# A change to a kernel

A Trainium2 kernel in Tile. Each change is traced through the code before it is run; then its result is given, and at the end why.

## The inputs

The reference program's inputs, by name, type and shape:

~~~text
L0_attn_x: float32 [16, 256, 256]
L0_attn_wq: float32 [256, 256]
L0_attn_wk: float32 [64, 256]
L0_attn_wv: float32 [64, 256]
L0_attn_wo: float32 [256, 256]
L0_ffn_Wr: float32 [8, 256]
L0_ffn_Wg: float32 [8, 256, 128]
L0_ffn_Wu: float32 [8, 256, 128]
L0_ffn_Wd: float32 [8, 128, 256]
L0_ffn_Wg_s: float32 [256, 128]
L0_ffn_Wu_s: float32 [256, 128]
L0_ffn_Wd_s: float32 [128, 256]
L1_attn_qkv_w: float32 [3072, 256]
L1_attn_g_w: float32 [2048, 256]
L1_attn_b_w: float32 [16, 256]
L1_attn_gk_w: float32 [16, 256]
L1_attn_conv_w: float32 [3072, 4]
L1_attn_out_norm_w: float32 [128]
L1_attn_o_w: float32 [256, 2048]
L1_ffn_lut: float32 [16]
L1_ffn_gate_idx: int32 [688, 256]
L1_ffn_up_idx: int32 [688, 256]
L1_ffn_down_idx: int32 [256, 688]
~~~

## The kernel

This version passes the check below. Parts that the changes do not touch are left out, as marked.

~~~python
from contextlib import ExitStack
from itertools import cycle
import numpy as np
import concourse.bass as bass
import concourse.tile as tile
from concourse import mybir
from concourse._compat import with_exitstack
F32 = mybir.dt.float32
I32 = mybir.dt.int32
U8 = mybir.dt.uint8
F16 = mybir.dt.float16
BF16 = mybir.dt.bfloat16
# ... lines 13 to 15 left out
AX = mybir.AxisListType
PSUM = bass.MemoryType.PSUM
DRAM = bass.MemoryType.DRAM
P = 128
B, S, D = 16, 256, 256
NT = B * S // P
NSB = NT // 4
# ... lines 23 to 25 left out
NE, INTER0 = 8, 128
H1, KV1, DK = 16, 4, 128
G = H1 // KV1
LEVELS = (2, 4, 8, 16, 32)
XS = 2.0**12
WS, NS, OS, HS = 2.0**13, 2.0**10, 20.0, 0.5
PS0_BUFS = {"s": 3, "m": 3, "e": 1, "y": 1}
PS0_ROLE = {"s": "s", "t": "s", "p": "m", "n": "e", "v": "m", "o": "m", "r": "s", "e": "e", "y": "y", "l": "m", "g": "m"}
PS_BUFS = {"pr": 2, "fr": 3, "bk": 3}
# ... lines 35 to 37 left out
def bcast(ap, axis, n):
    shape = list(ap.shape)
    shape.insert(axis, n)
    return ap.unsqueeze(axis).to_broadcast(shape)
def weave(*parts):
    turns = sorted((lo + (hi - lo) * (k + 0.5) / n, at, g) for at, (g, n, lo, hi) in enumerate((*x, 0, 1)[:4] if len(x) == 2 else x for x in parts) if g is not None for k in range(n))
    for _, _, g in turns:
        next(g, None)
@with_exitstack
def kernel_body(ctx: ExitStack, tc: tile.TileContext, a, out):
    nc = tc.nc
    PE, ACT, DVE, POOL = nc.tensor, nc.scalar, nc.vector, nc.gpsimd
    persist = ctx.enter_context(tc.tile_pool(name="persist", bufs=1))
    dram = ctx.enter_context(tc.tile_pool(name="scratch", bufs=1, space=DRAM))
    psum = None
    ident = persist.tile([P, P], F32, tag="ident", name="ident")
    nc.sync.dma_start(out=ident, in_=a["ident"])
# ... lines 55 to 59 left out
        )
    load_x(slice(0, 2))
    neghalf = persist.tile([P, 16], F32, tag="neghalf", name="neghalf")
    POOL.memset(neghalf, -0.5)
    def rsqrt_(t, n):
        POOL.tensor_tensor(t, t, neghalf[:, :n], ALU.pow)
    identh = persist.tile([P, P], F16, tag="identh", name="identh")
    DVE.tensor_copy(identh, ident)
    def normed(pool, name, tiles, xn, scale):
# ... lines 69 to 75 stand in the diff
        DVE.tensor_scalar(rs, mv[:, :n, 1], EPS, None, ALU.add)
# ... lines 77 to 84 stand in the diff
    def three(ps, l, r):
        todo = [(c, m, n) for c in range(2) for m, n in ((0, 0), (0, 1), (1, 0))]
        for k, (c, m, n) in enumerate(todo):
            PE.matmul(ps, lhsT=l[m][:, c], rhs=r[n][:, c], start=k == 0, stop=k == len(todo) - 1)
    def normed_pair(pool, tiles, tag, bufs, bank, dt=F32R, scale=1):
        n, nm = len(tiles), f"{tag}_{tiles[0]}"
        xn = pool.tile([P, n, D], F32, tag="ln_xn", name=f"xn_{nm}", bufs=1)
        normed(pool, nm, tiles, [xn[:, i] for i in range(n)], scale)
        pair = [pool.tile([P, 2, n * P], dt, tag=f"{tag}{m}", name=f"{tag}{m}_{nm}", bufs=bufs) for m in range(2)]
        cs = 4 // n
        for c0 in range(0, 2, cs):
            pt = bank(f"xnp_{nm}_{c0}").rearrange("p (c t) -> p c t", c=cs)
            for c in range(cs):
                for i in range(n):
                    PE.transpose(pt[:, c, i * P : (i + 1) * P], xn[:, i, (c0 + c) * P : (c0 + c + 1) * P], ident)
            halve([t[:, c0 : c0 + cs] for t in pair], pt)
        return pair
    ones = persist.tile([P, P], F32, tag="ones", name="ones")
    POOL.memset(ones, 1.0)
    def greatest_of(p, bank, ts, name, sizes=()):
        n = len(ts)
        m = p.tile([P, n], F32, tag="mx", name=f"mx_{name}", bufs=2)
        for k, parts in enumerate(ts):
            mk = p.tile([P, len(parts)], F32, tag=f"mk{k}", name=f"mk_{name}_{k}", bufs=2)
            for l, t in enumerate(parts):
                t = t("max")
                DVE.tensor_reduce(mk[:, l : l + 1], t, AX.XY if len(t.shape) == 3 else AX.X, ALU.max, apply_absolute_value=True)
                yield
            DVE.tensor_reduce(m[:, k : k + 1], mk, AX.X, ALU.max)
# ... lines 114 to 116 left out
        PE.transpose(pm[:n, :P], m, ident)
        mt = p.tile([n, 1], F32, tag="mt", name=f"mt_{name}", bufs=2)
        DVE.tensor_reduce(mt, pm[:n, :P], AX.X, ALU.max)
        diag = p.tile([n, n], F32, tag="diag", name=f"diag_{name}", bufs=2)
        DVE.tensor_scalar(diag, ident[:n, :n], mt[:, 0:1], None, ALU.mult)
        pb = bank(f"pb_{name}")
        PE.matmul(pb[:, :n], lhsT=ones[:n, :], rhs=diag, start=True, stop=True)
# ... lines 124 to 126 left out
    def scales(p, most, name, bufs=2):
        n = most.shape[-1]
        up, down = (p.tile([P, n], F32, tag=f"{k}_{name[:2]}", name=f"{k}_{name}", bufs=bufs) for k in ("up", "down"))
        DVE.reciprocal(up, most)
        DVE.tensor_scalar(up, up, WS, None, ALU.mult)
        DVE.tensor_scalar(down, most, 1.0 / (WS * NS), None, ALU.mult)
        return up, down
    def split(pair, t, scale):
        ACT.activation(pair[0], t, AF.Copy, scale=scale)
        DVE.scalar_tensor_tensor(pair[1], t, scale, pair[0], ALU.mult, ALU.subtract)
# ... lines 137 to 140 left out
            except StopIteration as e:
                return e.value
    wl = {k: dram.tile([cols, rows], F32, tag=f"wl_{k}", name=f"wl_{k}") for k, rows, cols in LOOKED_UP}
    def lookups(pool, bank):
        R, L = P // NLUT, 688
        def small(n, shape, dt=F32):
            return pool.tile([P] + shape, dt, tag=f"lk_{n}", name=f"lk_{n}", bufs=1)
        lut, value, entry, rest = small("lut", [1]), small("value", [1]), small("entry", [R]), small("rest", [R])
# ... lines 149 to 160 stand in the diff
            flat[name] = dram.tile([P, 2 * L], BF16, tag=f"ix_{name}", name=f"ix_{name}")
            src = a[name].rearrange("(p m) -> p m", p=P)
            for at in range(0, 2 * L, L):
                ix = pool.tile([P, L], I32, tag="lk_w", name=f"ix_{name}_{at}", bufs=1)
                xb = pool.tile([P, L], BF16, tag="lk_o", name=f"xb_{name}_{at}")
                nc.sync.dma_start(out=ix, in_=src[:, at : at + L])
                POOL.tensor_copy(xb, ix)
                nc.sync.dma_start(out=flat[name][:, at : at + L], in_=xb)
                yield
        for name, rows, cols in LOOKED_UP:
            n = rows // R
            for c in range(0, cols, P):
                m = min(P, cols - c)
                src = flat[name].rearrange("p m -> (p m)")[c * rows : (c + m) * rows].rearrange("(r m) -> r m", r=R)
                w = pool.tile([P, L], F32, tag="lk_w", name=f"lk_w_{name}_{c}", bufs=1)[:m, :rows].rearrange("p (r n) -> p r n", r=R)
                step = L // m
                for k0 in range(0, n, step):
                    ks = min(step, n - k0)
                    xb = pool.tile([P, L], BF16, tag="lk_x", name=f"xr_{name}_{c}_{k0}")[:, : ks * m]
# ... lines 180 to 189 stand in the diff
    onw, onw_size, most_conv = (persist.tile([P, 1], F32, tag=n, name=n) for n in ("onw", "onw_size", "most_conv"))
    beta = persist.tile([P, NT, H1], F32, tag="beta", name="beta")
    xd = [[dram.tile([P, 2, 512], F16, tag=f"xd{s}_{n}", name=f"xd{s}_{n}") for n in range(2)] for s in range(NSB)]
    al_d, dc_d = (dram.tile([NT, H1, P], F32, tag=n, name=n) for n in ("al_d", "dc_d"))
    ws = {}
    halves = lambda k, cols=slice(None): [a[k][c * P : (c + 1) * P, cols] for c in range(2)]
    def weights(j, p, one, stage):
        home = persist if j % 2 == 0 else p
        tile = lambda name, shape, dt=F32: home.tile([P] + shape, dt, tag=name, name=f"{name}_{j}", bufs=1)
        sources = lambda name, srcs: [lambda use, n=n, src=src: stage(f"{name}_{use}_{n}", src) for n, src in enumerate(srcs)]
        wqkv = [tile(f"wqkv{n}", [2, (G + 2) * P], F16) for n in range(2)]
        blocks = [(slice(G * j * P, G * (j + 1) * P), slice(0, G * P))]
        blocks += [(slice(at * P, (at + 1) * P), slice(to * P, (to + 1) * P)) for at, to in ((H1 + j, G), (H1 + KV1 + j, G + 1))]
        parts = sources(f"q{j}", [t for cols, _ in blocks for t in halves("qkvT", cols)])
        most = yield from greatest_of(p, one, [parts], f"q_{j}")
        up, down = scales(home, most, f"q_{j}", 1)
        for n, part in enumerate(parts):
            split([w[:, n % 2, blocks[n // 2][1]] for w in wqkv], part("split"), up[:, 0:1])
            yield
        cv = tile("cv", [G + 2, 4])
        for n, (at, to, m) in enumerate(((G * j, 0, G), (H1 + j, G, 1), (H1 + KV1 + j, G + 1, 1))):
            DVE.tensor_scalar(cv[:, to : to + m, :], conv[:, at : at + m, :], down[:, 0:1], None, ALU.mult)
        sv = tile("sv", [2])
        DVE.tensor_tensor(sv[:, 0:1], most[:, 0:1], most_conv, ALU.mult)
        DVE.tensor_scalar(sv[:, 0:1], sv[:, 0:1], 1e-12, 1e12, ALU.max, ALU.min)
        DVE.reciprocal(sv[:, 0:1], sv[:, 0:1])
        DVE.tensor_tensor(sv[:, 1:2], sv[:, 0:1], sv[:, 0:1], ALU.mult)
        DVE.tensor_scalar(sv[:, 1:2], sv[:, 1:2], DK * EPS, None, ALU.mult)
        ws[j] = dict(wqkv=wqkv, cv=cv, sv=sv)
        wg = [tile(f"wga{n}", [2, G * P], F16) for n in range(2)]
        wo = [tile(f"woa{n}", [G, D], F16) for n in range(2)]
        parts = sources(f"g{j}", halves("gT", slice(G * j * P, G * (j + 1) * P)) + [a["oT"][(G * j + h) * P : (G * j + h + 1) * P, :] for h in range(G)])
        most = yield from greatest_of(p, one, [parts[:2], parts[2:]], f"g_{j}", [(1, onw_size)])
        up, down = scales(home, most, f"g_{j}", 1)
        out = tile("outs", [3])
        DVE.tensor_tensor(out[:, 2:3], up[:, 1:2], onw, ALU.mult)
        for n, part in enumerate(parts):
            if n < 2:
                split([w[:, n] for w in wg], part("split"), up[:, 0:1])
            else:
                split([w[:, n - 2] for w in wo], part("split"), out[:, 2:3])
            yield
        DVE.tensor_scalar(out[:, 0:1], up[:, 0:1], OS / WS, None, ALU.mult)
        DVE.scalar_tensor_tensor(out[:, 1:2], down[:, 1:2], NS / OS, most[:, 0:1], ALU.mult, ALU.mult)
        ws[j].update(wg=wg, wo=wo, gdown=down, out=out)
    def gates(p, one):
        nc.sync.dma_start(out=conv, in_=a["conv"].rearrange("(n p) k -> p n k", p=P))
        nc.sync.dma_start(out=onw, in_=a["onw"].unsqueeze(1))
        DVE.scalar_tensor_tensor(onw_size, onw, -1.0, onw, ALU.mult, ALU.max)
        st = p.tile([P, 2, 2 * H1], F32, tag="ga", name="st_bgk", bufs=1)
        nc.sync.dma_start(out=st, in_=a["bgkT"].rearrange("(c p) n -> p c n", p=P))
        most = yield from greatest_of(p, one, [[lambda use: st], [lambda use: conv]], "bg")
        up, down = scales(p, most, "bg", 1)
# ... lines 243 to 259 stand in the diff
            DVE.tensor_scalar(l, e, 1.0, None, ALU.add)
            DVE.tensor_scalar(bt, z[:, :, :H1], 0.0, None, ALU.is_ge)
            DVE.tensor_tensor(bt, bt, e[:, :, :H1], ALU.max)
            DVE.reciprocal(l[:, :, :H1], l[:, :, :H1])
# ... lines 264 to 280 stand in the diff
        wpool = l0.enter_context(tc.tile_pool(name="w0", bufs=1))
        p = l0.enter_context(tc.tile_pool(name="a", bufs=2))
        def bank(name, tag, dt=F32):
            return psum.tile([P, 512 if dt == F32 else 1024], dt, tag=PS0_ROLE[tag], name=name, bufs=PS0_BUFS[PS0_ROLE[tag]])
        def load(name, shape, src, queue=nc.scalar):
            t = wpool.tile(list(shape), F32, tag=name, name=f"w_{name}")
            queue.dma_start(out=t, in_=src)
            return t
        def load_pair(name, shape, srcs):
            pair = [wpool.tile([P] + list(shape), F32R, tag=f"{name}{m}", name=f"w_{name}{m}") for m in range(2)]
            for n, (at, src) in enumerate(srcs):
                hi, lo = (at(t) for t in pair)
                st = p.tile([P, 512], F32, tag="e32", name=f"st_{name}_{n}", bufs=3)
                st = st[:, : hi.shape[1] * hi.shape[2]].rearrange("p (c n) -> p c n", c=hi.shape[1])
                nc.sync.dma_start(out=st, in_=src)
                halve((hi, lo), st)
            return pair
# ... lines 298 to 300 left out
        cos_t, sin_t, cosk_t, sink_t = (load(k, [P, S], a[k], nc.sync) for k in ("cos", "sin", "cosk", "sink"))
        mb = []
        for n in ("cmask", "cmaskT"):
            st = p.tile([P, P], F32, tag="t1", name=f"st_{n}", bufs=1)
            nc.sync.dma_start(out=st, in_=a[n])
            mb.append(wpool.tile([P, P], BF16, tag=n, name=f"w_{n}"))
            DVE.tensor_copy(mb[-1], st)
        identb = wpool.tile([P, P], BF16, tag="identb", name="identb")
        DVE.tensor_copy(identb, ident)
        Qt, Kt, V, qd, kd = [], [], [], [], []
        zero, one_ = (p.tile([P, S], BF16, tag=n, name=n, bufs=1) for n in ("zero", "one"))
        POOL.memset(zero, 0.0)
        POOL.memset(one_, 1.0)
        for n in range(3):
            Qt.append(wpool.tile([P, 4, 4, 2, P], BF16, tag=f"Qt{n}", name=f"Qt{n}"))
            Kt.append(wpool.tile([P, 2, 4, S], BF16, tag=f"Kt{n}", name=f"Kt{n}"))
# ... lines 317 to 321 left out
            qd.append(dram.tile([51, 2, 16 * S], BF16, tag=f"qd{n}", name=f"qd{n}"))
            kd.append(dram.tile([6, 8, 2, 2, 4 * S], BF16, tag=f"kd{n}", name=f"kd{n}"))
            nc.sync.dma_start(out=qd[n][48:].rearrange("n f (h t) -> (n f h) t", t=S), in_=zero[:96])
        for n in range(4):
            V.append(wpool.tile([P, 2, KV0, 25], BF16, tag=f"V{n}", name=f"V{n}"))
            POOL.memset(V[n][:, :, :, 0:1], 1.0)
        def prepare(b):
            if b + 1 < B:
                load_x(slice(2 * b + 2, 2 * b + 4))
            xT = normed_pair(p, range(2 * b, 2 * b + 2), "xT1", 1, lambda n: bank(n, "p"))
# ... lines 332 to 353 left out
            parts = both.bitcast(BF16).rearrange("p (m n t) -> p m n t", m=3, n=3)
# ... lines 355 to 380 left out
        def greatest(b):
# ... lines 382 to 388 left out
            nm = p.tile([P, 2, 32], F32, tag="nm", name=f"nm_{b}")
            for g in range(KV0):
                g2, half = g // 2, g % 2
                at = 16 * half + 4 * g2
# ... lines 393 to 398 left out
                for r2 in (0, 2):
# ... lines 400 to 403 left out
                    DVE.tensor_reduce(nm[:, 1, at + r2 : at + r2 + 2], ps, AX.X, ALU.max, negate=True)
                    yield
            np_ = p.tile([P, 2, 3, 32], BF16, tag="np", name=f"np_{b}", bufs=1)
            rest = p.tile([P, 2, 32], F32, tag="nr", name=f"nr_{b}", bufs=1)
            DVE.tensor_copy(np_[:, :, 0], nm)
            DVE.tensor_tensor(rest, nm, np_[:, :, 0], ALU.subtract)
            DVE.tensor_copy(np_[:, :, 1], rest)
            DVE.tensor_tensor(np_[:, :, 2], rest, np_[:, :, 1], ALU.subtract)
# ... lines 412 to 414 left out
            nt = p.tile([96, S], BF16, tag="nt", name=f"nt_{b}", bufs=1)
            DVE.tensor_copy(nt, pt[:96, :S])
            nd = dram.tile([96, S], BF16, tag="nd", name=f"nd_{b}", bufs=2)
# ... lines 418 to 422 left out
        def attention(b):
            qt, kt, v = Qt[b % 3], Kt[b % 3], V[b % 4]
            on = p.tile([P, 2, D], F32, tag="on", name=f"on_{b}", bufs=1)
            def weights(g):
                g2, half = g // 2, g % 2
                eh, el = [], []
                for n, (k, i) in enumerate(((0, 0), (0, 1), (1, 1))):
                    ps = bank(f"t_{b}_{g}_{n}", "t").rearrange("p (r q) -> p r q", r=4)
                    PE.matmul(ps, lhsT=kt[:, half, g2, k * P : (k + 1) * P], rhs=qt[:, g2, :, i, :], start=True, stop=k != i)
                    if k == i:
                        PE.matmul(ps, lhsT=identb, rhs=bcast(mb[1], 1, 4), start=False, stop=True)
                    e32 = p.tile([P, 4, P], F32, tag="e32", name=f"e32_{b}_{g}_{n}", bufs=3)
                    ACT.activation(e32, ps, AF.Exp, scale=SC0)
                    for name, es in (("eh", eh), ("el", el)):
                        es.append(p.tile([P, 4, P], F16, tag=name, name=f"{name}_{b}_{g}_{n}", bufs=5))
                    ACT.activation(eh[n], ps, AF.Exp, scale=SC0)
# ... lines 439 to 463 stand in the diff
            pt = bank(f"oT_{b}", "o")
            for i in range(2):
                for c in range(2):
                    PE.transpose(pt[:, c * S + i * P : c * S + (i + 1) * P], on[:, i, c * P : (c + 1) * P], ident)
            halve([t.rearrange("p c t -> p (c t)") for t in oT], pt)
            yield
            py = bank(f"y_{b}", "o").rearrange("p (i n) -> p i n", i=2)
            for i in range(2):
                three(py[:, i, :], [t[:, :, i * P : (i + 1) * P] for t in oT], wo)
# ... lines 473 to 502 stand in the diff
            DVE.tensor_tensor(d, top[1], top[0], ALU.subtract)
            ACT.activation(d, d, AF.Exp, scale=experts_down[0][:, 3:4])
            DVE.tensor_scalar(w1, d, 1.0, None, ALU.add)
# ... lines 506 to 527 stand in the diff
            last = b == B - 1
            y = bank(f"ye_{b}", "v" if last else "y").rearrange("p (i n) -> p i n", i=2)
            order = [NE] + list(range(NE))
            def up(e):
                if e < NE:
                    cb = p.tile([P, S], F32, tag="cb", name=f"cb_{b}_{e}", bufs=2)
                    nc.sync.dma_start(out=cb, in_=bcast(comb[e], 0, P))
                pgu = bank(f"pgu_{b}_{e}", "s" if last else "e").rearrange("p (n t) -> p n t", n=2)
                for n, w in enumerate((wg, wu)):
                    three(pgu[:, n], [t[:, e] for t in w], xT)
                h = p.tile([P, S], F32, tag="h", name=f"h_{b}_{e}")
# ... lines 539 to 549 stand in the diff
                for i in range(2):
                    for k, (m, n) in enumerate(((0, 0), (0, 1), (1, 0))):
                        PE.matmul(
                            y[:, i], lhsT=pair[m][:, i * P : (i + 1) * P], rhs=wd[n][:, e, :],
                            start=e == order[0] and i == k == 0, stop=e == order[-1] and i == 1 and k == 2)
            h = yield from up(order[0])
            for n, e in enumerate(order):
                nxt = (yield from up(order[n + 1])) if n < NE else None
                down(e, h)
                h = nxt
                yield
            xs = x[:, 2 * b : 2 * b + 2, :]
            DVE.scalar_tensor_tensor(xs, y, y_down[:, 0:1], xs, ALU.mult, ALU.add)
            yield
        wo = load_pair("wo", [2, D], [(whole, cpn(a["woT"]))])
        iota8 = load("iota8", [P, NE], a["iota8"].unsqueeze(0).to_broadcast([P, NE]))
        def pieces(name, rearr):
            def bring(src):
                def stage(use):
                    t = p.tile([P, 512], F32, tag="e32", name=f"st_{name}_{use}_{src.offset}", bufs=3)
                    t = t[:, : src.shape[1] * src.shape[2]].rearrange("p (c n) -> p c n", c=src.shape[1])
                    nc.sync.dma_start(out=t, in_=src)
                    return t
                return stage
            return [bring(rearr(a[name][e : e + 2])) for e in range(0, NE, 2)] + [bring(rearr(a[f"{name}_s"].unsqueeze(0)))]
        srcs = [pieces(n, lambda t: t.rearrange("e (c p) n -> p (e c) n", p=P)) for n in ("wg", "wu")]
        srcs.append(pieces("wd", lambda t: t.rearrange("e p n -> p e n")))
        wr32 = load("wr32", [P, 2, NE], cpn(a["wrT"]), nc.sync)
        half_down, y_down = (wpool.tile([P, 1], F32, tag=n, name=n) for n in ("half_down", "y_down"))
        experts_down = []
        def pair_of(name, shape):
            return [wpool.tile([P] + shape, F16, tag=f"{name}{m}", name=f"w_{name}{m}") for m in range(2)]
        wg, wu, wd, wr = pair_of("wg", [NE + 1, 2, INTER0]), pair_of("wu", [NE + 1, 2, INTER0]), pair_of("wd", [NE + 1, D]), pair_of("wr", [2, NE])
        def expert_weights():
            most = yield from greatest_of(p, lambda n: bank(n, "r"), srcs + [[lambda use: wr32]], "experts")
            up_, down = scales(wpool, most, "experts", 1)
            experts_down.append(down)
            DVE.tensor_scalar(half_down, down[:, 0:1], 0.5, None, ALU.mult)
            DVE.tensor_tensor(y_down, most[:, 0:1], most[:, 1:2], ALU.mult)
            DVE.scalar_tensor_tensor(y_down, y_down, 1.0 / (HS * WS), most[:, 2:3], ALU.mult, ALU.mult)
            split(wr, wr32, up_[:, 3:4])
            for n in (NE // 2, *range(NE // 2)):
                for k, w in enumerate((wg, wu, wd)):
                    at = [t[:, 2 * n : min(2 * n + 2, NE + 1)] for t in w]
                    split(at if k == 2 else [t.rearrange("p e c n -> p (e c) n") for t in at], srcs[k][n]("split"), up_[:, k : k + 1])
                    yield
# ... lines 596 to 612 stand in the diff
        wpool = l3.enter_context(tc.tile_pool(name="w3", bufs=1))
        p = l3.enter_context(tc.tile_pool(name="c", bufs=2))
        NF, tags = len(FC), {"g": 2, "u": 2, "y": 2, "t": 2}
        def bank(name, tag):
            return psum.tile([P, 512], F32, tag=tag, name=name, bufs=tags[tag])
        def pairs(name, shape):
            return [wpool.tile([P] + shape, F32R, tag=f"{name}{m}", name=f"{name}{m}") for m in range(2)]
        wg1, wu1, wd1 = pairs("wg1", [2, NF * P]), pairs("wu1", [2, NF * P]), pairs("wd1", [NF, D])
        for pair, k in ((wg1, "gidx"), (wu1, "uidx")):
            for c in range(2):
# ... lines 623 to 625 left out
                halve([w[:, c] for w in pair], t)
        t = p.tile([P, NF, D], F32, tag="std", name="std", bufs=1)
        POOL.memset(t[:, NF - 1, :], 0.0)
        for n, (r0, rows) in enumerate(FC):
            nc.sync.dma_start(out=t[:rows, n, :], in_=wl["didx"][r0 : r0 + rows, :])
        halve(wd1, t)
        def up(s, xT, h):
            for n in range(NF):
                pg, pu = bank(f"fg_{s}_{n}", "g"), bank(f"fu_{s}_{n}", "u")
                for ps, w in ((pg, wg1), (pu, wu1)):
                    three(ps, [t[:, :, n * P : (n + 1) * P] for t in w], xT)
# ... lines 637 to 639 left out
                ACT.copy(h[0][:, n, :], sg)
                POOL.tensor_tensor(h[1][:, n, :], sg, h[0][:, n, :].bitcast(F32), ALU.subtract)
                yield
        def down(s, h):
            y = p.tile([P, 4, D], F32, tag="y", name=f"y_{s}")
            for i2 in range(2):
                py = bank(f"fy_{s}_{i2}", "y").rearrange("p (i n) -> p i n", i=2)
                for i in range(2):
                    at = slice((2 * i2 + i) * P, (2 * i2 + i + 1) * P)
                    todo = [(n, m, o) for n in range(NF) for m, o in ((0, 0), (0, 1), (1, 0))]
# ... lines 650 to 657 left out
        xT, last = ahead(0), None
        for s in range(NSB):
# ... lines 660 to 662 left out
            xT = ahead(s + 1) if s + 1 < NSB else None
            last = down(s, h)
        for _ in last:
# ... lines 666 to 670 left out
def gated_delta(tc, ctx, a, x, ident, identh, ones, psum, made, ws, weights, rsqrt_):
    nc = tc.nc
    PE, ACT, DVE, POOL = nc.tensor, nc.scalar, nc.vector, nc.gpsimd
    xd, al_d, dc_d, beta = made
    wp = ctx.enter_context(tc.tile_pool(name="w2", bufs=1))
    p = ctx.enter_context(tc.tile_pool(name="b", bufs=2))
    def bank(name, tag, dt=F32):
        return psum.tile([P, 512 if dt == F32 else 1024], dt, tag=tag, name=name, bufs=PS_BUFS[tag])
    one = lambda name: bank(name, "pr")
    def const(name, shape=(P, P), dt=F32):
# ... lines 681 to 698 left out
    def three(ps, w, wcols, xs, xcols, flip=False):
        todo = [(c, m, n) for c in range(2) for m, n in ((0, 0), (0, 1), (1, 0))]
        for k, (c, m, n) in enumerate(todo):
            l, r = w[m][:, c, wcols], xs[n][:, c, xcols]
            PE.matmul(ps, lhsT=r if flip else l, rhs=l if flip else r, start=k == 0, stop=k == len(todo) - 1)
    def project(s, j, xT, w, r):
        nm = f"{s}_{j}"
        eq = p.tile([P, 4, G], F32, tag="eq", name=f"eq_{nm}", bufs=3)
# ... lines 707 to 765 left out
        r.update(eq=eq)
        yield
    def decays(s, j, b, r):
        nm, hs = f"{s}_{j}_{b}", slice(G * j, G * j + G)
# ... lines 770 to 783 left out
    def front(s, j, b, pr, r):
        nm, A = f"{s}_{j}_{b}", r["A"]
# ... lines 786 to 807 left out
        X = p.tile([P, G, P, 2], F16, tag="X", name=f"X_{nm}")
# ... lines 809 to 811 left out
        for s_ in LEVELS:
            even = lambda t: t.rearrange("p h (n two e) c -> p h n two e c", two=2, e=s_)[:, :, :, 0]
            py = bank(f"Y_{nm}_{s_}", "fr").rearrange("p (c h n) -> p c h n", c=2, h=G)
            pz = bank(f"Z_{nm}_{s_}", "fr").rearrange("p (h n c) -> p h n c", c=2, h=G)
# ... lines 816 to 837 left out
        py = bank(f"Y_{nm}_64", "fr").rearrange("p (c h n) -> p c h n", c=2, h=G)
# ... lines 839 to 842 left out
        ACT.activation(Y, py, AF.Copy, scale=XS**-2)
# ... lines 844 to 849 left out
        pz = bank(f"Z_{nm}_64", "fr").rearrange("p (c h n) -> p c h n", c=2, h=G)
# ... lines 851 to 855 left out
        for c in range(2):
            pa = bank(f"qk_{nm}_{c}", "fr").rearrange("p (h t) -> p h t", h=G)
# ... lines 858 to 861 left out
    def back(s, j, b, pr, xT, w, r):
        nm = f"{s}_{j}_{b}"
# ... lines 864 to 899 left out
            DVE.scalar_tensor_tensor(f[:, c], f[:, c], 1.0 / DK, pr["eq"][:, 2 * b + c, :], ALU.mult, ALU.add)
# ... lines 901 to 905 left out
        def gated(c, O):
# ... lines 907 to 910 left out
            pair = half("gh", F16), half("gl", F16)
# ... lines 912 to 914 left out
        def add(c, pair):
            py = bank(f"y_{nm}_{c}", "bk")[:, :D]
            todo = [(h, m, n) for h in range(G) for m, n in ((0, 0), (0, 1), (1, 0))]
# ... lines 918 to 935 left out
        ks = ps("ks")
        per_head(lambda h: PE.matmul(ks[:, h, :], lhsT=kd[:, h, :], rhs=S0[:, h, :], start=True, stop=True))
        R, Rh = half("R"), half("Rh", F16)
# ... lines 939 to 953 left out
        pair = gated(0, O0)
# ... lines 955 to 958 left out
        pair = gated(1, O1)
# ... lines 960 to 964 left out
    xTs, prs, rs = {}, {}, {}
    def stage(name, src):
# ... lines 967 to 976 left out
    def unit(make, *more):
        def of(i):
            n, b = units[i]
            s, j = steps[n]
            yield from make(s, j, b, *[m[n] for m in more], *([ws[j]] if make is back else []), rs.setdefault(i, {}))
# ... lines 982 to 984 left out
    at = lambda i, lo, hi: (i + lo, i + hi)
# ... lines 986 to 1053 left out
~~~

## The check

Each version is built for the chip and then run in the instruction-level simulator with its race detector on. The run must end, and the outputs must be finite and agree with the reference within bounds. A version can fail by a data race, a semaphore race, a deadlock, NaN or inf, wrong values, a read of memory that it has not written, or a refusal by the build. The simulator fills memory that was never written with NaN and refuses most reads of bytes that still belong to an earlier tile. Tile gives a tile its slot at its first write; tiles of one tag take their slots in the order in which the code first writes them, while other ready work may be reordered; a deadlock over slots is found when the kernel is built. The race detector takes semaphore waits and drains, with what follows from them, as order. Queue order serves between TensorE's matmuls and transposes, except in the row-tile case below; on another engine it does not order a compute instruction's write after an earlier compute instruction's read, whatever the distance. It also counts as data races, when nothing orders them, two engines on one PSUM bank and 32-partition quadrant, reads included; two matmuls from different row tiles of one tiling mode into one bank and quadrant; and two Pool instructions in which different Q7 cores both read or both write the same 16 partitions, the cores being counted from each operand's start partition. A wait on an engine's compute instruction covers its earlier compute instructions. Most reads of SBUF or PSUM bytes last written under another tensor's name are refused, padding included.

## Change 1, to the kernel above

~~~diff
--- before.py
+++ after.py
@@ -69,7 +69,7 @@
         n = len(tiles)
         st = pool.tile([P, 4, 6], F32, tag="ln_st", name=f"st_{name}", bufs=2)
         mv = pool.tile([P, 4, 2], F32, tag="ln_mv", name=f"mv_{name}", bufs=2)
-        rs = pool.tile([P, 4], F32, tag="ln_rs", name=f"rs_{name}", bufs=2)[:, :n]
+        rs, shift = (pool.tile([P, 4], F32, tag=f"ln_{k}", name=f"{k}_{name}", bufs=2)[:, :n] for k in ("rs", "shift"))
         for i, t in enumerate(tiles):
             DVE.bn_stats(st[:, i, :], x[:, t, :])
             DVE.bn_aggr(mv[:, i, :], st[:, i, :])
@@ -77,8 +77,9 @@
         rsqrt_(rs, n)
         if scale != 1:
             DVE.tensor_scalar(rs, rs, scale, None, ALU.mult)
+        DVE.scalar_tensor_tensor(shift, mv[:, :n, 0], -1.0, rs, ALU.mult, ALU.mult)
         for i, t in enumerate(tiles):
-            DVE.tensor_scalar(xn[i], x[:, t, :], mv[:, i, 0:1], rs[:, i : i + 1], ALU.subtract, ALU.mult)
+            ACT.activation(xn[i], x[:, t, :], AF.Identity, bias=shift[:, i : i + 1], scale=rs[:, i : i + 1])
     def halve(pair, src):
         ACT.copy(pair[0], src)
         DVE.tensor_tensor(pair[1], src, pair[0].bitcast(F32) if pair[0].dtype == F32R else pair[0], ALU.subtract)
@@ -149,12 +150,12 @@
         nc.sync.dma_start(out=lut, in_=bcast(a["lut"], 1, R).unsqueeze(2))
         nc.sync.dma_start(out=value, in_=a["value"])
         nc.sync.dma_start(out=entry, in_=a["rows8"])
-        parts = small("parts", [R, 3], BF16)
+        parts = small("parts", [3, R], BF16)
         DVE.tensor_scalar(entry, entry, lut[:, 0:1], None, ALU.mult)
-        DVE.tensor_copy(parts[:, :, 0], entry)
-        DVE.tensor_tensor(rest, entry, parts[:, :, 0], ALU.subtract)
-        DVE.tensor_copy(parts[:, :, 1], rest)
-        DVE.tensor_tensor(parts[:, :, 2], rest, parts[:, :, 1], ALU.subtract)
+        DVE.tensor_copy(parts[:, 0], entry)
+        DVE.tensor_tensor(rest, entry, parts[:, 0], ALU.subtract)
+        DVE.tensor_copy(parts[:, 1], rest)
+        DVE.tensor_tensor(parts[:, 2], rest, parts[:, 1], ALU.subtract)
         yield
         flat = {}
         for name in wl:
@@ -180,10 +181,11 @@
                     nc.sync.dma_start(out=xb, in_=bcast(src[:, k0 * m : (k0 + ks) * m], 0, NLUT))
                     hot = pool.tile([P, L], BF16, tag="lk_o", name=f"hot_{name}_{c}_{k0}")[:, : ks * m]
                     DVE.tensor_scalar(hot, xb, value[:, 0:1], None, ALU.is_equal)
-                    ps = bank(f"lk_{name}_{c}_{k0}")[:m, : ks * R * 3].rearrange("p (k r n) -> p r k n", k=ks, n=3)
+                    ps = bank(f"lk_{name}_{c}_{k0}")[:m, : ks * R].rearrange("p (k r) -> p k r", k=ks)
                     for k in range(ks):
-                        PE.matmul(ps[:, :, k, :], lhsT=hot[:, k * m : (k + 1) * m], rhs=parts, start=True, stop=True)
-                    DVE.tensor_reduce(w[:, :, k0 : k0 + ks], ps, AX.X, ALU.add)
+                        for h in range(3):
+                            PE.matmul(ps[:, k], lhsT=hot[:, k * m : (k + 1) * m], rhs=parts[:, h], start=h == 0, stop=h == 2)
+                    ACT.copy(w[:, :, k0 : k0 + ks], ps.rearrange("p k r -> p r k"))
                     yield
                 nc.sync.dma_start(out=wl[name][c : c + m, :], in_=w.rearrange("p r n -> p (r n)"))
     conv = persist.tile([P, 24, 4], F32, tag="conv", name="conv")
@@ -243,17 +245,20 @@
         DVE.tensor_copy(most_conv, most[:, 1:2])
         bgk = [p.tile([P, 2, 2 * H1], F16, tag=f"bgk{n}", name=f"bgk{n}", bufs=1) for n in range(2)]
         split(bgk, st, up[:, 0:1])
-        def of(b):
-            xT = normed_pair(p, range(2 * b, 2 * b + 2), "xT3", 1, one, F16, NS)
-            for d, t in zip(xd[b // 2], xT):
-                nc.sync.dma_start(out=d[:, :, b % 2 * S : b % 2 * S + S], in_=t)
-            yield
-            pz = one(f"gz_{b}")[:, : 4 * H1].rearrange("p (i n) -> p i n", i=2)
-            for i in range(2):
+        def of(bs):
+            n, h = 2 * len(bs), 2 * len(bs) * H1
+            nm = bs[0]
+            xT = normed_pair(p, range(2 * nm, 2 * nm + n), "xT3", 1, one, F16, NS)
+            for k, b in enumerate(bs):
+                for d, t in zip(xd[b // 2], xT):
+                    nc.sync.dma_start(out=d[:, :, b % 2 * S : b % 2 * S + S], in_=t[:, :, k * S : k * S + S])
+            yield
+            pz = one(f"gz_{nm}")[:, : 2 * h].rearrange("p (i n) -> p i n", i=n)
+            for i in range(n):
                 three(pz[:, i, :], [t[:, :, i * P : (i + 1) * P] for t in xT], bgk)
-            parts = p.tile([P, 4, 2, 2 * H1], F32, tag="ga", name=f"ga_{b}", bufs=1)
-            z, e, l, g = (parts[:, n] for n in range(4))
-            g, bt = g[:, :, :H1], beta[:, 2 * b : 2 * b + 2, :]
+            parts = p.tile([P, 4, n, 2 * H1], F32, tag="ga", name=f"ga_{nm}", bufs=1)
+            z, e, l, g = (parts[:, k] for k in range(4))
+            g, bt = g[:, :, :H1], beta[:, 2 * nm : 2 * nm + n, :]
             DVE.tensor_scalar(z, pz, down[:, 0:1], None, ALU.mult)
             DVE.scalar_tensor_tensor(e, z, -1.0, z, ALU.mult, ALU.min)
             ACT.activation(e, e, AF.Exp)
@@ -264,17 +269,17 @@
             DVE.tensor_tensor(bt, bt, l[:, :, :H1], ALU.mult)
             ACT.activation(l[:, :, H1:], l[:, :, H1:], AF.Ln)
             DVE.scalar_tensor_tensor(g, z[:, :, H1:], 0.0, l[:, :, H1:], ALU.min, ALU.subtract)
-            gd = p.tile([P, 2 * H1], F32, tag="gd", name=f"gd_{b}", bufs=1)
-            ACT.activation(gd.rearrange("p (i h) -> p i h", i=2), g, AF.Exp, scale=1.0 / 16.0)
-            yield
-            pa = one(f"gc_{b}")
-            PE.transpose(pa[: 2 * H1, :P], gd, ident)
-            al, dc = p.tile([2 * H1, 2 * P], F32, tag="al", name=f"al_{b}", bufs=1).rearrange("p (n t) -> n p t", n=2)
-            DVE.tensor_copy(al, pa[: 2 * H1, :P])
-            DVE.tensor_tensor_scan(dc, al, ones[: 2 * H1, :], 1.0, ALU.mult, ALU.mult)
+            gd = p.tile([P, 4 * H1], F32, tag="gd", name=f"gd_{nm}", bufs=1)[:, :h]
+            ACT.activation(gd.rearrange("p (i h) -> p i h", i=n), g, AF.Exp, scale=1.0 / 16.0)
+            yield
+            pa = one(f"gc_{nm}")
+            PE.transpose(pa[:h, :P], gd, ident)
+            al, dc = p.tile([4 * H1, 2 * P], F32, tag="al", name=f"al_{nm}", bufs=1)[:h].rearrange("p (n t) -> n p t", n=2)
+            DVE.tensor_copy(al, pa[:h, :P])
+            DVE.tensor_tensor_scan(dc, al, ones[:h, :], 1.0, ALU.mult, ALU.mult)
             DVE.memset(al[:, 0:1], 0.0)
             for d, t in ((al_d, al), (dc_d, dc)):
-                nc.sync.dma_start(out=d[2 * b : 2 * b + 2].rearrange("i h t -> (i h) t"), in_=t)
+                nc.sync.dma_start(out=d[2 * nm : 2 * nm + n].rearrange("i h t -> (i h) t"), in_=t)
             yield
         return of
     def layer0(l0):
@@ -439,25 +444,30 @@
                     POOL.tensor_tensor(el[n], e32, eh[n], ALU.subtract)
                     yield
                 return eh, el
-            def values(g, eh, el):
-                po = bank(f"po_{b}_{g}", "v")[:, :200].rearrange("p (i h n) -> p i h n", i=2, h=4)
+            def values(g, eh, el, po):
+                g2 = g % 2
                 for r in range(4):
                     for i, parts in enumerate((((0, 0),), ((1, 0), (2, 1)))):
                         todo = [(e[n][:, r, :], v[:, k, g, :m]) for n, k in parts for e, m in ((eh, 25), (el, 17))]
                         for at, (l, w) in enumerate(todo):
-                            PE.matmul(po[:, i, r, : w.shape[-1]], lhsT=l, rhs=w, start=at == 0, stop=at == len(todo) - 1)
-                sums = p.tile([P, 2, 4, 8], F32, tag="sums", name=f"sums_{b}_{g}", bufs=1)
-                rinv = p.tile([P, 2, 4], F32, tag="rinv", name=f"rinv_{b}_{g}", bufs=1)
+                            PE.matmul(po[:, i, g2, r, : w.shape[-1]], lhsT=l, rhs=w, start=at == 0, stop=at == len(todo) - 1)
+                if g2 == 0:
+                    return
+                sums = p.tile([P, 2, 8, 8], F32, tag="sums", name=f"sums_{b}_{g}", bufs=1)
+                po = po.rearrange("p i g h n -> p i (g h) n")
                 DVE.tensor_reduce(
                     sums.rearrange("p i h d -> p (i h) d"),
                     po[:, :, :, 1:].rearrange("p i h (n d) -> p (i h) d n", n=3), AX.X, ALU.add)
-                DVE.reciprocal(rinv, po[:, :, :, 0])
+                DVE.reciprocal(po[:, :, :, 0], po[:, :, :, 0])
+                at = 32 * (g - 1)
                 DVE.tensor_tensor(
-                    on[:, :, 32 * g : 32 * g + 32].rearrange("p i (h d) -> p i h d", d=8), sums, bcast(rinv, 3, 8), ALU.mult)
+                    on[:, :, at : at + 64].rearrange("p i (h d) -> p i h d", d=8), sums, bcast(po[:, :, :, 0], 3, 8), ALU.mult)
             e = yield from weights(0)
             for g in range(KV0):
                 nxt = (yield from weights(g + 1)) if g + 1 < KV0 else None
-                values(g, *e)
+                if g % 2 == 0:
+                    po = bank(f"po_{b}_{g}", "v")[:, :400].rearrange("p (i g h n) -> p i g h n", i=2, g=2, h=4)
+                values(g, *e, po)
                 yield
                 e = nxt
             oT = [p.tile([P, 2, S], F32R, tag=f"oT{m}", name=f"oT{m}_{b}", bufs=1) for m in range(2)]
@@ -473,30 +483,31 @@
             xb = x[:, 2 * b : 2 * b + 2, :]
             DVE.tensor_tensor(xb, xb, py, ALU.add)
             yield
-        def route(b, xT):
+        def route(bs, xT):
+            b, n, T = bs[0], 2 * len(bs), S * len(bs)
             pr = bank(f"pr_{b}", "r")
-            three(pr[:NE, :S], wr, xT)
-            lT = p.tile([P, S], F32, tag="h", name=f"lT_{b}")[:NE]
-            DVE.tensor_copy(lT, pr[:NE, :S])
-            pl = bank(f"pl_{b}", "r")[:, : 2 * NE].rearrange("p (i e) -> p i e", i=2)
-            for i in range(2):
+            three(pr[:NE, :T], wr, xT)
+            lT = p.tile([P, 512], F32, tag="e32", name=f"lT_{b}", bufs=3)[:NE, :T]
+            DVE.tensor_copy(lT, pr[:NE, :T])
+            pl = bank(f"pl_{b}", "r")[:, : n * NE].rearrange("p (i e) -> p i e", i=n)
+            for i in range(n):
                 PE.transpose(pl[:, i, :], lT[:, i * P : (i + 1) * P], ident[:NE, :NE])
             yield
-            def small(n, w=NE):
-                return p.tile([P, 2, w], F32, tag=f"rt_{n}", name=f"rt_{n}_{b}", bufs=1)
+            def small(k, w=NE):
+                return p.tile([P, 4, w], F32, tag=f"rt_{k}", name=f"rt_{k}_{b}", bufs=1)[:, :n]
             l1, l2 = small("l1"), small("l2")
             DVE.tensor_copy(l1, pl)
             top, hot = [], []
-            for n, l in enumerate((l1, l2)):
-                m, eq, first, one = small(f"m{n}", 1), small(f"eq{n}"), small(f"f{n}", 1), small(f"one{n}")
+            for k, l in enumerate((l1, l2)):
+                m, eq, first, one = small(f"m{k}", 1), small(f"eq{k}"), small(f"f{k}", 1), small(f"one{k}")
                 DVE.tensor_reduce(m[:, :, 0], l, AX.X, ALU.max)
-                DVE.tensor_tensor(eq, l, m.to_broadcast([P, 2, NE]), ALU.is_equal)
-                DVE.tensor_tensor(eq, eq, bcast(iota8, 1, 2), ALU.mult)
+                DVE.tensor_tensor(eq, l, m.to_broadcast([P, n, NE]), ALU.is_equal)
+                DVE.tensor_tensor(eq, eq, bcast(iota8, 1, n), ALU.mult)
                 DVE.tensor_reduce(first[:, :, 0], eq, AX.X, ALU.max)
-                DVE.tensor_tensor(one, eq, first.to_broadcast([P, 2, NE]), ALU.is_equal)
+                DVE.tensor_tensor(one, eq, first.to_broadcast([P, n, NE]), ALU.is_equal)
                 top.append(m)
                 hot.append(one)
-                if n == 0:
+                if k == 0:
                     DVE.scalar_tensor_tensor(l2, one, -1e30, l1, ALU.mult, ALU.add)
                 yield
             d, w1, w2 = small("d", 1), small("w1", 1), small("w2", 1)
@@ -506,22 +517,25 @@
             DVE.reciprocal(w1, w1)
             DVE.tensor_tensor(w2, d, w1, ALU.mult)
             cs = small("cs")
-            DVE.tensor_tensor(cs, hot[0], w1.to_broadcast([P, 2, NE]), ALU.mult)
-            DVE.tensor_tensor(hot[1], hot[1], w2.to_broadcast([P, 2, NE]), ALU.mult)
+            DVE.tensor_tensor(cs, hot[0], w1.to_broadcast([P, n, NE]), ALU.mult)
+            DVE.tensor_tensor(hot[1], hot[1], w2.to_broadcast([P, n, NE]), ALU.mult)
             DVE.tensor_tensor(cs, cs, hot[1], ALU.add)
             pc = bank(f"pc_{b}", "r")
-            for i in range(2):
+            for i in range(n):
                 PE.transpose(pc[:NE, i * P : (i + 1) * P], cs[:, i, :], ident)
-            cT = p.tile([P, S], F32, tag="h", name=f"cT_{b}")[:NE]
-            ACT.copy(cT, pc[:NE, :S])
-            cd = dram.tile([NE, S], F32, tag="cd", name=f"cd_{b}", bufs=2)
-            nc.sync.dma_start(out=cd, in_=cT)
+            cT = p.tile([P, 512], F32, tag="e32", name=f"cT_{b}", bufs=3)[:NE, :T]
+            ACT.copy(cT, pc[:NE, :T])
+            cd = dram.tile([NE, 2 * S], F32, tag="cd", name=f"cd_{b}", bufs=2)
+            nc.sync.dma_start(out=cd[:, :T], in_=cT)
             return cd
         routed = {}
-        def ready(b):
-            xT = normed_pair(p, range(2 * b, 2 * b + 2), "xT2", 2, lambda n: bank(n, "r"), F16, NS)
-            yield
-            routed[b] = xT, (yield from route(b, xT))
+        def ready(bs):
+            xT = normed_pair(p, range(2 * bs[0], 2 * bs[-1] + 2), "xT2", 2, lambda n: bank(n, "r"), F16, NS)
+            yield
+            cd = yield from route(bs, xT)
+            for k, b in enumerate(bs):
+                at = slice(k * S, (k + 1) * S)
+                routed[b] = [t[:, :, at] for t in xT], cd[:, at]
             yield
         def experts(b):
             xT, comb = routed.pop(b)
@@ -539,11 +553,11 @@
                 ACT.activation(h, pgu[:, 0], AF.Tanh, scale=half_down[:, 0:1])
                 yield
                 DVE.scalar_tensor_tensor(h, h, 1.0, pgu[:, 1], ALU.add, ALU.mult)
-                DVE.scalar_tensor_tensor(h, pgu[:, 0], 0.5 * HS / (WS * NS) ** 2, h, ALU.mult, ALU.mult)
                 if e < NE:
                     POOL.tensor_tensor(h, h, cb, ALU.mult)
+                DVE.scalar_tensor_tensor(pgu[:, 1], pgu[:, 0], 0.5 * HS / (WS * NS) ** 2, h, ALU.mult, ALU.mult)
                 pair = [p.tile([P, S], F16, tag=f"h{m}", name=f"h{m}_{b}_{e}") for m in range(2)]
-                halve(pair, h)
+                halve(pair, pgu[:, 1])
                 yield
                 return pair
             def down(e, pair):
@@ -596,17 +610,29 @@
         of = []
         def ready_gates():
             of.append((yield from gates(p, lambda n: bank(n, "g"))))
-        def to_gates(b):
-            yield from of[0](b)
+        def to_gates(bs):
+            yield from of[0](bs)
         def stage(name, src):
             t = p.tile([P, 512], F32, tag="e32", name=f"st_{name}", bufs=3)[:, : src.shape[-1]]
             nc.sync.dma_start(out=t, in_=src)
             return t
-        STREAMS = ((prepare, 7, -3.4, -2.4), (greatest, 26, -1.7, -0.55), (attention, 34, 0, 0.9), (ready, 5, 1.3, 1.75), (experts, 28, 1.75, 2.65), (to_gates, 3, 2.65, 3.15))
+        STREAMS = ((prepare, 7, -3.4, -2.4), (greatest, 26, -1.7, -0.55), (attention, 34, 0, 0.9))
+        TOGETHER = [(0,)] + [(b, b + 1) for b in range(1, B - 3, 2)] + [(b,) for b in range(B - 3, B)]
+        READY, EXPERTS, GATES = (5, 1.15, 1.5), (28, 1.5, 2.4), (3, 3.3, 3.8)
+        TAIL = {
+            B - 4: ((1.15, 1.5), (1.5, 2.35), (3.2, 3.6)), B - 3: ((1.3, 1.6), (2.2, 2.95), (2.95, 3.2)),
+            B - 2: ((1.25, 1.5), (1.95, 2.6), (2.6, 2.8)), B - 1: ((0.97, 1.15), (1.6, 2.2), (2.2, 2.4))}
         LOOK, LOAD, EXW, GTW = (120, 1, 16), (26, 5, 16), (31, -2.4, 1), (3, 1, 1.2)
-        TAIL = {B - 2: ((1.2, 1.5), (1.5, 2.3), (2.3, 2.6)), B - 1: ((0.95, 1.1), (1.1, 1.9), (1.9, 2.2))}
-        at = lambda b, k: TAIL[b][k - 3] if k > 2 and b in TAIL else STREAMS[k][2:]
-        weave(*((make(b), n, *(b + t for t in at(b, k))) for b in range(B) for k, (make, n, *_) in enumerate(STREAMS)), (lookups(p, lambda n: bank(n, "l")), *LOOK), (weights(0, p, lambda n: bank(n, "g"), stage), *LOAD), (expert_weights(), *EXW), (ready_gates(), *GTW))
+        todo = [(make(b), n, b + lo, b + hi) for b in range(B) for make, n, lo, hi in STREAMS]
+        for bs in TOGETHER:
+            b, n = bs[-1], len(bs)
+            (r0, r1), (e0, e1), (g0, g1) = TAIL[b] if b in TAIL else (READY[1:], EXPERTS[1:], GATES[1:])
+            todo.append((ready(bs), READY[0], b + r0, b + r1))
+            for k in range(n):
+                at = b + e0 + k * (e1 - e0)
+                todo.append((experts(bs[k]), EXPERTS[0], at, at + e1 - e0))
+            todo.append((to_gates(bs), GATES[0], b + g0, b + g1))
+        weave(*todo, (lookups(p, lambda n: bank(n, "l")), *LOOK), (weights(0, p, lambda n: bank(n, "g"), stage), *LOAD), (expert_weights(), *EXW), (ready_gates(), *GTW))
     def attention1(l1):
         gated_delta(tc, l1, a, x, ident, identh, ones, psum, (xd, al_d, dc_d, beta), ws, weights, rsqrt_)
     def ffn(l3):
~~~

### Trace

1. Hunks in order.
 - `normed`: new tag `ln_shift` (2 bufs); the final normalise moves from DVE to ACT.
 - `lookups`: `parts` becomes [3, R]; three accumulating matmuls per `k`; `ACT.copy` evacuates into `w`.
 - `gates.of(bs)`: one or two batches, up to 4 tiles; tags `xT3`, `ga`, `gd`, `al`.
 - `values`: one `po` bank (role "m") serves two groups; `rinv` is gone.
 - `route`/`ready`: up to 4 tiles; `lT` and `cT` move to tag `e32`; `cd` is [NE, 2S].
 - `experts.up`: the final product goes to `pgu[:, 1]`.
 - Schedule: `TOGETHER`, `TAIL`, new turn windows.

2. `normed`. `shift` is written by DVE as mean * -1 * rs, after the optional scaling of `rs`. ACT then gives rs*x + shift, which is (x-mean)*rs. Both pointers are [P,1] fp32 in SBUF. The Trainium skill's page on ScalarE gives out = func(scale*in + bias), with [128,1] operands permitted. Only [:, :n] is written and only columns i < n are read. With n=4, `st` and `mv` still have 4 rows. Closed by `for i, t in enumerate(tiles)`.

3. `lookups`. DVE writes `parts[:, 0]`, `[:, 1]`, `[:, 2]`, each [P,R], before the first matmul. For each `k`: h=0 has start and overwrites, h=1 and h=2 add. Does the start for k=1 damage k=0? It clears bits across the bank, not data, and the k=0 group is already closed, so no later matmul accumulates there. `ks*R` columns are a third of the old width, so they fit. The copy's input is `p r k` = [m,R,ks] and its output `w[:, :, k0:k0+ks]` is [m,R,ks]. The sum of the three bf16 parts is now formed in fp32 PSUM; it is the same sum. One yield per step is kept, so LOOK's 120 is undisturbed.

4. `normed_pair` with n=4: `cs = 4 // n` = 1, so c0 = 0 and 1. Each pass fills a bank of 1*512 fp32 and halves it into `t[:, c0:c0+1]`, shape [P,1,512]. With n=2, cs=2 gives 2*256. Every column of the pair is written.

5. `of(bs)`, pair (1,2): nm=1, n=4, h=64. `xd[0][:, :, 256:512]` gets t[:, :, 0:256], and `xd[1][:, :, 0:256]` gets t[:, :, 256:512]. `pz` is 128 columns as [4,32]. `gd` is [P,64] with column i*16+head; its transpose gives 64 rows, and `al_d[2:6]` as (i h) is 64 rows. `beta[:, 2:6]` matches. A single batch gives h=32 and rows 0-31 of the 64-row tile. `ga` also backs `st`, whose readers end in `split` before any `of`. Three yields remain, matching 3 turns.

6. `values`. `po` takes 400 columns = 2*2*4*25, i.e. 1600 bytes of one bank. Strides are i=200, g=100, h=25. Since 4*25=100, `(g h)` merges; since 8*25=200, `(i h)` merges in the reduction. Each (i, r) group starts with `eh` at 25 columns, then `el` adds over 17, so all 25 are written. Even g then odd g: the odd group's starts clear bits of finished columns only. At g=1, `at` = 0 and the output is on[:, :, 0:64]; at g=7, `at` = 192, ending at 256. Column order 32g+8h+d holds.

7. Is the in-place reciprocal legal? It reads and writes fp32 PSUM on DVE, and a 4-byte write is allowed. The following multiply takes `sums` from SBUF and only `po[..., 0]` from PSUM, so there is one PSUM tensor input. The next tile's PE write into that slot waits on the DVE readers through Tile's release.

8. Does holding `po` over several turns starve role "m" (3 bufs)? Attention windows are b..b+0.9, so one `po` is held at a time. `eh`/`el` have 5 slots against six live: the third of group g+1 waits for `values(g)`. For odd g, `values` needs no new slot. For even g it needs one "m" slot; the other "m" users (`p`, `l`, `g`) evacuate with no need of a later `values`. The last batch's `y` takes "m" at 16.6, after attention has ended at 15.9. No cycle.

9. `lT` and `cT` now compete in `e32` (3 bufs). The e32 tile of the blocked third piece is held until `values(g)`, and its "s" bank with it. If `route` runs in that gap: `pr` takes a second "s", `lT` a second `e32`, `pl` another "s"; the copies and the transposes then release them. `values(g)` needs none of these. `cT` is released by its DMA. Closed.

10. `route` shapes with T=512: `pr[:8,:512]` is one bank; `pl` is 32 columns as [4,8]; `pc` holds four 128-column transposes. `small` yields [P,n,w], and every broadcast uses n. The renamed loop variable `k` keeps `n` intact. `cd[:, :T]` is written, and readers take `cd[:, at]` inside T; `comb[e]` is a 256-element row. The 5 turns of `ready`: one after `normed_pair`, one after `pl`, two in the loop, one at the end. `routed` is set before the fifth yield.

11. `up`. DVE's first product reads pgu[:,1] into `h`, POOL multiplies `h` by `cb` in SBUF, then DVE writes pgu[:,1] from pgu[:,0] (PSUM) and `h` (SBUF). Again one PSUM input and fp32 out. `halve` reads pgu[:,1] with ACT, then with DVE against SBUF `pair[0]`. POOL never touches PSUM. The factors only change order. The "e" bank is held longer, but `up(e+1)` writes its bank after `up(e)`'s halve, so one slot suffices.

12. Schedule, single slot of "y". Experts windows: batch 0 at 1.5-2.4; pair (1,2) at 3.5-4.4 and 4.4-5.3; (3,4) at 5.5-7.3; (9,10) at 11.5-13.3; (11,12) at 13.5-14.35 and 14.35-15.2; 13 at 15.2-15.95; 14 at 15.95-16.6; 15 at 16.6-17.2. None overlap. Turns are 9*2 in `up`, 9 in the loop and 1 at the end, making 28.

13. Do producers come before consumers? `ready` for (1,2) starts at 3.15, attention 2 ends at 2.9; for 15 it starts at 15.97 with its first turn near 15.99, and attention's last turn is near 15.89. Expert weights finish their 31 turns before 1, and the first `ready` is at 1.15. Gates (1,2) begin at 5.3 just after experts 2; gates 13, 14, 15 begin at 15.95, 16.6, 17.2. `of[0]` exists from 1.2, and the first use is 3.3.

14. Lifetimes of `xT2` (2 bufs): (9,10) is live to 13.3 and (11,12) is made from 13.15: two. 13 is made at 14.3 while (11,12) lives to 15.2: two. 14 is made from 15.25, after that. 15 is made at 15.99, after 13 ended at 15.95. Never three.

15. Space: `ln_xn` +2048, `xT2` +4096, `xT3` +2048, `ga` +1024, `sums` +256, and small tags, about 10 KiB per partition. Many pool tiles are left out, so the total cannot be formed. This is the residual risk.

16. Weighing: no printed access lacks a writer, an order or a legal operand, and no slot cycle appears. The riskiest new access is the shared `po` bank with the in-place reciprocal, closed by `if g2 == 0: return` and the single PSUM input of each DVE instruction. The forecast is that the version passes, with unseen SBUF space as the main way it could fail.

Verdict before the run: it passes the check (chance of passing: 82 in 100).

### Result

The version passed the check. It also gave the right result on a Trainium2 chip.

## Why change 1 passed

A near version deadlocked:

~~~text
DeadlockException: Deadlock detected!
Tile ye_13_17872 (needed by I-18008, InstMatmult from kernel.py::566) is waiting for a slot of tag 'y' of pool 'ps_layer0' (bufs=1); all of that tag's slots are held by ye_12_17191.
Tile pgu_13_1_18044 (needed by I-18045, InstMatmult from kernel.py::89) is waiting for a slot of tag 'e' of pool 'ps_layer0' (bufs=1); all of that tag's slots are held by pgu_12_7_17968.
Tile cb_13_3_18287 (needed by I-18288, InstDMACopy from kernel.py::548) is waiting for a slot of tag 'cb' of pool 'a' (bufs=2); all of that tag's slots are held by cb_13_1_18042, cb_13_2_18166.
[cut]
~~~

From that version to this one:

~~~diff
--- before.py
+++ after.py
@@ -620,5 +620,7 @@
         TOGETHER = [(0,)] + [(b, b + 1) for b in range(1, B - 3, 2)] + [(b,) for b in range(B - 3, B)]
         READY, EXPERTS, GATES = (5, 1.15, 1.5), (28, 1.5, 2.4), (3, 3.3, 3.8)
-        TAIL = {B - 3: ((1.3, 1.6), (2.05, 2.85), (2.85, 3.15)), B - 2: ((1.2, 1.5), (1.8, 2.5), (2.5, 2.8)), B - 1: ((0.95, 1.1), (1.45, 2.1), (2.1, 2.4))}
+        TAIL = {
+            B - 4: ((1.15, 1.5), (1.5, 2.35), (3.2, 3.6)), B - 3: ((1.3, 1.6), (2.2, 2.95), (2.95, 3.2)),
+            B - 2: ((1.25, 1.5), (1.95, 2.6), (2.6, 2.8)), B - 1: ((0.97, 1.15), (1.6, 2.2), (2.2, 2.4))}
         LOOK, LOAD, EXW, GTW = (120, 1, 16), (26, 5, 16), (31, -2.4, 1), (3, 1, 1.2)
         todo = [(make(b), n, b + lo, b + hi) for b in range(B) for make, n, lo, hi in STREAMS]
~~~

The likeliest break was the accumulator `y = bank(f"ye_{b}", "v" if last else "y")`. `"y": 1` gives it one slot, held from the first `down` matmul to the final `DVE.scalar_tensor_tensor(xs, y, ...)`. The holds of `y` by batches 0 to 14 must therefore follow each other; the last batch takes its accumulator from role "m".

The added entry `B - 4: ((1.15, 1.5), (1.5, 2.35), ...)` puts batch 12 at 14.35 to 15.2. `B - 3` starts at 15.2, batch 14 at 15.95, batch 15 at 16.6, so the turns do not interleave.

The near version had no `B - 4` entry. Batch 12 ran on `EXPERTS` from 14.4 to 15.3, while 13 began at 13 + 2.05 = 15.05. The message shows this pair: `ye_13` waits for tag 'y', held by `ye_12`, and `pgu_13_1` waits on `pgu_12_7`.

The rest of the cycle is cut. Likely batch 13's `h0`/`h1` pairs, waiting for `ye_13`, held the slots that batch 12's `halve` needed.

Batch 14 (15.8 against 15.85) also overlapped there. The rule comes from the code and the message: a one-slot tile spanning many turns needs disjoint holds, from first write to last access, where the waiting batch can hold other slots that the holder still needs. The near version gave no program, so nothing reached a chip.

The trace in hindsight. The forecast was right. Step 12 decided it: its windows recount correctly, and steps 13 and 14 hold for producers and the two-slot tags.

Step 8 is false at "For odd g, `values` needs no new slot": odd g first writes `sums`, one slot of its own tag with `bufs=1`, freed by the multiply into `on`. Its list of other "m" users also omits `o`, which attention takes for `oT` and `y` only after its last `values`. The conclusion stands.

Step 16 ranked the shared `po` bank as riskiest, while the near run broke on tag 'y'. Step 15 rested on left-out tiles; the successful build settles its space doubt.

To carry over. When a change regroups or retimes woven generators, list each window's start and end in absolute turns and check that the holds, from first write to last access, of a one-slot tag held across many turns, such as an accumulator bank, do not overlap, especially where default timing meets special tail entries.
